# Reordering the Vector engine's per-step work in the graph/routing pipeline, with the rank accumulator moved to another PSUM bank and the low-half weight split cut into pieces

A Trainium2 kernel in raw Bass, reviewed for correctness before it was run.

## The reference

~~~python
import numpy as np
import jax
import jax.numpy as jnp
def _softmax(x, axis=-1):
    return jax.nn.softmax(x, axis=axis)
def _gelu(x):
    return jax.nn.gelu(x, approximate=True)
def _silu(x):
    return jax.nn.silu(x)
def _sigmoid(x):
    return jax.nn.sigmoid(x)
def _layernorm(x, axis=-1, eps=1e-05):
    m = jnp.mean(x, axis=axis, keepdims=True)
    v = jnp.var(x, axis=axis, keepdims=True)
    return (x - m) / jnp.sqrt(v + eps)
def _scatter_add(tgt, idx, src, axis=0):
    return tgt.at[idx].add(src)
def _segment_sum(src, seg, n):
    return jax.ops.segment_sum(src, seg, n)
kernel_name = 'mk_adj_ffn_d1_adj_r2_368e29'
def setup_inputs(seed: int=0):
    np.random.seed(seed)
    _w = jnp.asarray
    def _rec_inputs():
        import jax
        import jax.numpy as jnp
        _gk = jax.random.key(seed)
        x = -0.0002928 + 1 * jax.random.normal(jax.random.fold_in(_gk, 1), (2048, 256), jnp.float32)
        _a = jax.random.bernoulli(jax.random.fold_in(_gk, 2), 0.000976562, (2048, 2048))
        _a = jnp.logical_or(_a, jnp.swapaxes(_a, -1, -2))
        _a = jnp.logical_or(_a, jnp.eye(2048, dtype=bool))
        adj = _a.astype(jnp.int32)
        return (x, adj)
    x, adj = _rec_inputs()
    def _L0_gnn_setup():
        import jax, jax.numpy as jnp
        import numpy as np
        N, D_IN, D_OUT = (4096, 256, 256)
        key = jax.random.key(seed)
        ks = jax.random.split(key, 8)
        scale_in = 1.0 / np.sqrt(D_IN)
        scale_cat = 1.0 / np.sqrt(2 * D_OUT)
        return {'x': jax.random.normal(ks[0], (N, D_IN), dtype=jnp.float32), 'adj': jax.random.randint(ks[1], (N, N), 0, 2, dtype=jnp.int32), 'W_self': jax.random.uniform(ks[2], (D_IN, D_OUT), jnp.float32, -scale_in, scale_in), 'b_self': jax.random.uniform(ks[3], (D_OUT,), jnp.float32, -scale_in, scale_in), 'W_nb': jax.random.uniform(ks[4], (D_IN, D_OUT), jnp.float32, -scale_in, scale_in), 'b_nb': jax.random.uniform(ks[5], (D_OUT,), jnp.float32, -scale_in, scale_in), 'W_comb': jax.random.uniform(ks[6], (2 * D_OUT, D_OUT), jnp.float32, -scale_cat, scale_cat), 'b_comb': jax.random.uniform(ks[7], (D_OUT,), jnp.float32, -scale_cat, scale_cat)}
    _L0_gnn_all = _L0_gnn_setup()
    _L0_gnn_in = {k: v for k, v in _L0_gnn_all.items() if k in ('W_self', 'b_self', 'W_nb', 'b_nb', 'W_comb', 'b_comb')}
    del _L0_gnn_all
    def _L0_ffn_setup():
        import jax, jax.numpy as jnp
        import numpy as np
        B, S, H, I, E, K = (8, 2048, 256, 1024, 8, 2)
        key = jax.random.key(seed)
        ks = jax.random.split(key, 7)
        sH = 1.0 / np.sqrt(H)
        sI = 1.0 / np.sqrt(I)
        return {'x': jax.random.normal(ks[0], (B, S, H), dtype=jnp.float32), 'gate_w': jax.random.uniform(ks[1], (H, E), jnp.float32, -sH, sH), 'gate_b': jnp.zeros((E,), jnp.float32), 'w1': jax.random.uniform(ks[2], (E, H, I), jnp.float32, -sH, sH), 'b1': jax.random.uniform(ks[3], (E, I), jnp.float32, -sH, sH), 'w2': jax.random.uniform(ks[4], (E, I, H), jnp.float32, -sI, sI), 'b2': jax.random.uniform(ks[5], (E, H), jnp.float32, -sI, sI)}
    _L0_ffn_all = _L0_ffn_setup()
    _L0_ffn_in = {k: v for k, v in _L0_ffn_all.items() if k in ('gate_w', 'gate_b', 'w1', 'b1', 'w2', 'b2')}
    del _L0_ffn_all
    return {'x': x, 'adj': adj, 'L0_gnn_W_self': _L0_gnn_in['W_self'], 'L0_gnn_b_self': _L0_gnn_in['b_self'], 'L0_gnn_W_nb': _L0_gnn_in['W_nb'], 'L0_gnn_b_nb': _L0_gnn_in['b_nb'], 'L0_gnn_W_comb': _L0_gnn_in['W_comb'], 'L0_gnn_b_comb': _L0_gnn_in['b_comb'], 'L0_ffn_gate_w': _L0_ffn_in['gate_w'], 'L0_ffn_gate_b': _L0_ffn_in['gate_b'], 'L0_ffn_w1': _L0_ffn_in['w1'], 'L0_ffn_b1': _L0_ffn_in['b1'], 'L0_ffn_w2': _L0_ffn_in['w2'], 'L0_ffn_b2': _L0_ffn_in['b2']}
def reference(x, adj, L0_gnn_W_self, L0_gnn_b_self, L0_gnn_W_nb, L0_gnn_b_nb, L0_gnn_W_comb, L0_gnn_b_comb, L0_ffn_gate_w, L0_ffn_gate_b, L0_ffn_w1, L0_ffn_b1, L0_ffn_w2, L0_ffn_b2):
    import jax
    import jax.numpy as jnp
    def _L0_gnn_ref(x, adj, W_self, b_self, W_nb, b_nb, W_comb, b_comb):
        import jax, jax.numpy as jnp
        import numpy as np
        N, D_IN, D_OUT = (4096, 256, 256)
        mask = (adj > 0).astype(x.dtype)
        deg = jnp.sum(mask, axis=1, keepdims=True)
        agg = mask @ x / jnp.maximum(deg, 1.0)
        self_f = x @ W_self + b_self
        nb_f = agg @ W_nb + b_nb
        combined = jnp.concatenate([self_f, nb_f], axis=-1)
        out = combined @ W_comb + b_comb
        return jax.nn.relu(out)
    def _L0_ffn_ref(x, gate_w, gate_b, w1, b1, w2, b2):
        import jax, jax.numpy as jnp
        import numpy as np
        B, S, H, I, E, K = (8, 2048, 256, 1024, 8, 2)
        gate_probs = jax.nn.softmax(x @ gate_w + gate_b, axis=-1)
        top_v, top_i = jax.lax.top_k(gate_probs, K)
        top_w = jax.nn.softmax(top_v, axis=-1)
        out = jnp.zeros_like(x)
        for e in range(E):
            ce = jnp.sum(jnp.where(top_i == e, top_w, 0.0), axis=-1)
            h = jax.nn.relu(jnp.einsum('bsh,hi->bsi', x, w1[e]) + b1[e])
            ye = jnp.einsum('bsi,ih->bsh', h, w2[e]) + b2[e]
            out = out + ce[..., None] * ye
        return out
    x = x + _L0_gnn_ref(_layernorm(x, axis=-1), adj, L0_gnn_W_self, L0_gnn_b_self, L0_gnn_W_nb, L0_gnn_b_nb, L0_gnn_W_comb, L0_gnn_b_comb)
    x = x + _L0_ffn_ref(_layernorm(x, axis=-1)[None], L0_ffn_gate_w, L0_ffn_gate_b, L0_ffn_w1, L0_ffn_b1, L0_ffn_w2, L0_ffn_b2)[0]
    return x
_drawn_inputs = setup_inputs
def setup_inputs(seed=0):
    import zlib
    import numpy as np
    out = dict(_drawn_inputs(seed))
    spreads = {'L0_ffn_gate_b': (0.0, 0.1)}
    factors = {'L0_gnn_b_self': 3.321, 'L0_gnn_b_nb': 3.139, 'L0_ffn_b1': 5.527, 'L0_ffn_b2': 4.428}
    for name, (base, spread) in spreads.items():
        noise = np.random.default_rng([zlib.crc32(name.encode()), seed]).standard_normal(out[name].shape)
        drawn = base * np.exp(spread * noise) if base else spread * noise
        out[name] = jnp.asarray(drawn.astype(out[name].dtype))
    for name, factor in factors.items():
        out[name] = (out[name] * factor).astype(out[name].dtype)
    return out
~~~

## The kernel before

This version passed the check below.

Parts that the change does not touch are left out, as marked.

~~~python
from contextlib import ExitStack
import concourse.bass as bass
from concourse import mybir
F32 = mybir.dt.float32
F16 = mybir.dt.float16
BF16 = mybir.dt.bfloat16
I32 = mybir.dt.int32
U32 = mybir.dt.uint32
ALU = mybir.AluOpType
ACT = mybir.ActivationFunctionType
AX = mybir.AxisListType.X
RADD = bass.bass_isa.ReduceOp.add
AT = bass.IndirectOffsetOnAxis
P = 128
EPS = 1e-5
TOP_EXP = 15
def wait(eng, sem, value):
    if isinstance(value, int) and value <= 0:
        return
    eng.wait_ge(sem, value)
def gnn_moe_kernel(nc, x, adj, w_self, b_self, w_nb, b_nb, w_comb, b_comb,
                   gate_w, gate_b, w1, b1, w2, b2, out):
    N, D = x.shape
    E, _, I = w1.shape
    KD = D // P
    KI = I // P
    NT = N // P
    HJ = NT // 2
    SLOT_TILES = (2 * N + E * (P - 1)) // P
    BLOCKS = N // P
    ROW = D + 2
    assert NT == 2 * E and BLOCKS * E == P and KD == 2
    hrows = nc.dram_tensor("hrows", [N, ROW], F32, kind="Internal").ap()
    idtab = nc.dram_tensor("idtab", [P, P], I32, kind="Internal").ap()
    idtab_flat = idtab.rearrange("b (s a) -> (b s) a", a=1)
    with ExitStack() as ctx:
        def sb(name, shape, dt):
            return ctx.enter_context(nc.sbuf_tensor(name, shape, dt))
        def psum(name, shape, dt):
            return ctx.enter_context(nc.psum_tensor(name, shape, dt))
        def sem(name):
            return ctx.enter_context(nc.semaphore(name))
# ... lines 43 to 45 left out
        XH = sb("XH", [P, NT, D + 2], F16)
        XL = sb("XL", [P, NT, D], F16)
# ... lines 48 to 59 left out
        NB = E * KI + 2 * KD
# ... lines 61 to 161 left out
        act32 = ws_flat[:, 0:KI * P].rearrange("p (c s) -> p c s", c=KI)
        hid_h = ws_flat[:, 1024:2048].bitcast(F16).rearrange("p (b c s) -> p b c s", b=2, c=KI)
        hid_l = ws_flat[:, 2048:3072].bitcast(F16).rearrange("p (b c s) -> p b c s", b=2, c=KI)
        b2_all = adj_rows[:].rearrange("p u n -> p (u n)").bitcast(F32).rearrange("p (e d) -> p e d", e=E)
        XL_flat = XL[:].rearrange("p t d -> p (t d)")
        mt_flat = maskT[:].rearrange("p u j s -> p (u j s)")
        xg = mt_flat[:, 0:4 * ROW].bitcast(F32).rearrange("p (b d) -> p b d", b=2)
        xgT = mt_flat[:, 2080:3104].rearrange("p (b j s) -> p b j s", b=2, j=4)
        yg = XL_flat[:, 0:1024].bitcast(F32).rearrange("p (b d) -> p b d", b=2)
        y32 = XL_flat[:, 1024:1536].bitcast(F32)
        gate = sb("gate", [P, SLOT_TILES], F32)
        bank = [psum(f"bank{i}", [P, 512], F32) for i in range(8)]
        mask_ps = [bank[i][:].bitcast(BF16).rearrange("p (j s) -> p j s", s=P) for i in range(2)]
        agg_ps = [bank[2], bank[3]]
        deg_ps = bank[4][:, 0:1]
        pre_ps = bank[5]
        hT_ps = bank[6][:, 0:D].rearrange("p (k s) -> p k s", s=P)
        lg_ps = bank[7][:, 0:E]
        rank_ps = bank[4][:, 16:16 + E]
        cnt_ps = bank[7][:, 32:32 + E]
        s_xin = [sem(f"s_xin{g}") for g in range(4)]
        s_wself = sem("s_wself")
        s_wcomb = sem("s_wcomb")
        s_small = sem("s_small")
        s_const = sem("s_const")
        s_set = sem("s_set")
        s_rstd = sem("s_rstd")
        s_xn = sem("s_xn")
        s_xh = sem("s_xh")
        s_xl = sem("s_xl")
        s_setT = sem("s_setT")
        s_setTc = sem("s_setTc")
        s_setP = sem("s_setP")
        s_setPc = sem("s_setPc")
        s_bcols = sem("s_bcols")
        s_bias = sem("s_bias")
        s_b1T = sem("s_b1T")
# ... lines 199 to 206 left out
        s_hst = [sem(f"s_hst{u}") for u in range(2)]
        s_idst = [sem(f"s_idst{u}") for u in range(2)]
        s_tr = [sem("s_trA"), sem("s_trB")]
        s_mask = [sem("s_maskA"), sem("s_maskB")]
        s_agg = sem("s_agg")
        s_deg = sem("s_deg")
        s_rdeg = sem("s_rdeg")
# ... lines 214 to 269 left out
        s_y32 = sem("s_y32")
        s_yg = sem("s_yg")
        s_add = sem("s_add")
        x_t = x.rearrange("(t p) d -> t p d", p=P)
        out_t = out.rearrange("(t p) d -> t p d", p=P)
        adj_t = adj.rearrange("(t p) j -> t p j", p=P)
        hrows_t = hrows.rearrange("(t p) d -> t p d", p=P)
        w1_t = w1.rearrange("e (k p) i -> e p k i", p=P)
        w2_t = w2.rearrange("e (c p) d -> e p c d", p=P)
        def stage_w(u):
            return w_stage[:, u].rearrange("p (k i) -> p k i", k=KD if u == 0 else KI)
        def wsplit(u, e):
            if u == 0:
                hi, lo = W1H[:, e], W1L[:, e]
            else:
                hi, lo = W2S[:, e, :, 0:D], W2S[:, e, :, D:2 * D]
            return hi.rearrange("p a k i -> p (a k) i"), lo.rearrange("p a k i -> p (a k) i")
        ROUTE_LAST = NT + 1
        RANK_LAST = NT + 2
        LAST = NT + 3
        def graph_steps(eng, step):
            for s in range(6):
                step(s, s % 2, s // 2)
            with eng.Fori(0, NT // 2 - 5) as q:
                for u in range(2):
                    step(q * 2 + (6 + u), u, q + 3)
            for s in range(NT - 4, LAST + 1):
                step(s, s % 2, s // 2)
        def is_step(s, lo, hi):
            return not isinstance(s, int) or lo <= s <= hi
        def slot_steps(eng, step, new_round=None, rounds=(SLOT_TILES - 3) // 4, end=SLOT_TILES):
            step(0, 0, 0)
            step(1, 1, 0)
            with eng.Fori(0, rounds) as q:
                if new_round:
                    new_round()
                for j in range(4):
# ... lines 307 to 314 left out
        def _(sp):
# ... lines 316 to 326 left out
            def load_w(i, u, k):
                src = w1_t if u == 0 else w2_t
                e = k
                sp.dma_start(stage_w(u), src[bass.ds(e, 1)].rearrange("a p k i -> p (a k) i")).then_inc(s_w[u], 16)
            load_w(0, 0, 0)
            load_w(1, 1, 0)
            def step(s, u, k):
                if is_step(s, 0, NT - 1):
                    wait(sp, s_h, s - 1)
                    wait(sp, s_x1st[u], 16 * k)
                    sp.dma_start(x1[:, u], x_t[bass.ds(s, 1)].rearrange("t p d -> p (t d)")).then_inc(s_x[u], 16)
                if is_step(s, 1, NT - 2):
                    wait(sp, s_wlo, s)
                    load_w(s + 1, 1 - u, k + u)
                if is_step(s, 1, NT):
                    wait(sp, s_x1, s)
                    sp.dma_start(out_t[bass.ds(s - 1, 1)].rearrange("t p d -> p (t d)"), x1[:, 1 - u]).then_inc(s_x1st[1 - u], 16)
                if is_step(s, 2, ROUTE_LAST):
                    wait(sp, s_hlo, s - 1)
                    wait(sp, s_meta, s - 1)
                    sp.dma_start(hrows_t[bass.ds(s - 2, 1)].rearrange("t p d -> p (t d)"), hrow[:, u]).then_inc(s_hst[u], 16)
            graph_steps(sp, step)
            sp.wait_ge(s_tr[1], NT)
            sp.dma_start(b2_all, b2.rearrange("e d -> (e d)").partition_broadcast(P).rearrange("p (e d) -> p e d", e=E)).then_inc(s_b2, 16)
        @block.gpsimd
        def _(pool):
            for t in (ident_f, ident_b, ident_h):
                pool.memset(t[:], 0.0).then_inc(s_gps, 1)
            pool.memset(before[:], 1.0).then_inc(s_gps, 1)
            pool.memset(zero_ids[:], 0).then_inc(s_gps, 1)
            pool.wait_ge(s_gps, 5)
            pool.dma_start(idtab, zero_ids[:]).then_inc(s_idz, 16)
            def load_adj(s, u):
                pool.dma_start(adj_rows[:, u], adj_t[bass.ds(s, 1)].rearrange("t p j -> p (t j)")).then_inc(s_adj[u], 16)
            load_adj(0, 0)
            load_adj(1, 1)
# ... lines 363 to 365 left out
            pool.affine_select(out=before[:], in_=before[:], compare_op=ALU.is_gt, fill=0.0, base=0,
                               pattern=[[1, P]], channel_multiplier=-1).then_inc(s_const, 1)
            pool.memset(ones_b[:], 1.0).then_inc(s_const, 1)
            pool.memset(XH[:, :, D:D + 2], 1.0).then_inc(s_const, 1)
            pool.memset(chosen_sum[:], 0.0).then_inc(s_const, 1)
            pool.memset(minus_half[:], -0.5).then_inc(s_const, 1)
            pool.iota(iota_e[:], pattern=[[1, E]], base=0, channel_multiplier=0, allow_small_or_imprecise_dtypes=True).then_inc(s_const, 1)
            pool.iota(expert_base[:], pattern=[[N, E]], base=0, channel_multiplier=0, allow_small_or_imprecise_dtypes=True).then_inc(s_const, 1)
            pool.iota(expert_blk[:], pattern=[[BLOCKS, E]], base=0, channel_multiplier=0, allow_small_or_imprecise_dtypes=True).then_inc(s_const, 1)
            pool.iota(iota_p[:], pattern=[[0, 1]], base=0, channel_multiplier=1, allow_small_or_imprecise_dtypes=True).then_inc(s_const, 1)
            pool.iota(iota_f[:], pattern=[[1, P]], base=0, channel_multiplier=0, allow_small_or_imprecise_dtypes=True).then_inc(s_const, 1)
            pool.iota(slot_ids[:].rearrange("p (t c) -> p t c", c=2), pattern=[[2 * P, NT], [1, 2]], base=0, channel_multiplier=2).then_inc(s_const, 1)
            pool.wait_ge(s_const, 14)
            pool.wait_ge(s_set, NT + NT + 1)
# ... lines 380 to 387 left out
            def step(s, u, k):
                if is_step(s, 4, LAST):
                    wait(pool, s_dest, s - 3)
                    pool.nop(nofuse=True)
                    pool.tensor_copy(ids_now[:, u], slot_ids[:, bass.ds((s - 4) * 2, 2)]).then_inc(s_idn, 1)
                    wait(pool, s_idn, s - 3)
                    pool.nop(nofuse=True)
                    for c in range(2):
                        pool.indirect_dma_start(out=idtab_flat, out_offset=AT(ap=dest_i[:, u, c:c + 1], axis=0),
                                                in_=ids_now[:, u, c:c + 1], in_offset=None).then_inc(s_idst[u], 16)
                if is_step(s, 2, ROUTE_LAST):
                    wait(pool, s_hst[u], 16 * (k - 1))
# ... lines 400 to 405 left out
                    pool.nop(nofuse=True)
                    pool.tensor_tensor(halves[:, D:2 * D], h32[:], halves[:, 0:D], ALU.subtract).then_inc(s_hlo, 1)
                if is_step(s, 0, NT - 4):
                    wait(pool, s_tr[1], s + 2)
# ... lines 410 to 420 left out
            for u in range(2):
                pool.wait_ge(s_idst[u], 32 * (NT // 2))
            pool.wait_ge(s_blk, 1)
            pool.indirect_dma_start(out=ids[0:SLOT_TILES, :], out_offset=None, in_=idtab,
# ... lines 425 to 429 left out
            def gather(t, u):
                pool.tensor_copy(src_now[:, u:u + 1], tile_src[:, bass.ds(t, 1)]).then_inc(s_src, 1)
                wait(pool, s_src, t + 1)
                pool.nop(nofuse=True)
# ... lines 434 to 444 left out
            def scatter(t, u):
                pool.tensor_copy(dst_now[:, u:u + 1], tile_dst[:, bass.ds(t, 1)]).then_inc(s_dst, 1)
                wait(pool, s_dst, t + 1)
                pool.nop(nofuse=True)
# ... lines 449 to 452 left out
                pool.indirect_dma_start(out=out, out_offset=AT(ap=dst_now[:, u:u + 1], axis=0),
                                        in_=yg[:, u], in_offset=None, bounds_check=N - 1, oob_is_err=False,
                                        compute_op=ALU.add).then_inc(s_add, 16)
            def step(t, u, k):
                if is_step(t, 0, SLOT_TILES - 4):
# ... lines 458 to 463 left out
        def _(act):
# ... lines 465 to 474 left out
            def step(s, u, k):
                if is_step(s, 1, NT):
                    wait(act, s_agg, s)
                    wait(act, s_pre, s - 1)
                    act.activation(cT[:], agg_ps[1 - u][:].rearrange("p (k s) -> p k s", s=P), ACT.Copy).then_inc(s_ctc, 1)
                    hi, _ = wsplit(1 - u, bass.ds(k if u else k - 1, 1))
                    wait(act, s_scale, s)
                    act.activation(hi, stage_w(1 - u), ACT.Copy,
                                   scale=w_scale[:, bass.ds(s - 1, 1)].bitcast(F32)).then_inc(s_whi, 1)
                if is_step(s, 0, NT - 1):
                    junk, _ = wsplit(u, bass.ds(k, 1))
                    wait(act, s_w[u], 16 * (k + 1))
                    wait(act, s_frc, s - 1)
                    act.activation(junk, stage_w(u), ACT.Square, accum_out=ssq[:, u:u + 1]).then_inc(s_sq, 1)
                if is_step(s, 2, ROUTE_LAST):
                    wait(act, s_ht, s - 1)
                    wait(act, s_lg, s - 2)
                    act.activation(hT[:], hT_ps, ACT.Copy).then_inc(s_htc, 1)
                if is_step(s, 1, NT):
                    wait(act, s_pre, s)
                    wait(act, s_rdeg, s)
                    wait(act, s_prec, s - 1)
                    act.activation(mean_nb[:], pre_ps[:, 0:D], ACT.Copy, scale=rdeg[:, 1 - u:2 - u]).then_inc(s_nb, 1)
                if is_step(s, 2, ROUTE_LAST):
                    wait(act, s_shift, s - 1)
                    act.activation(pexp[:], lshift[:], ACT.Exp, accum_out=psum_e[:]).then_inc(s_pexp, 1)
                    wait(act, s_vdiff, s - 1)
                    act.activation(ediff[:], vdiff[:], ACT.Exp).then_inc(s_ediff, 1)
            graph_steps(act, step)
            act.wait_ge(s_param, 1)
            act.wait_ge(s_wlo, NT)
            act.wait_ge(s_table, 1)
            def step(t, u, k):
# ... lines 508 to 518 left out
        def _(dve):
# ... lines 520 to 529 left out
            dve.wait_ge(s_set, n)
            dve.tensor_scalar(ln_ve[:], ln_mv[:, :, 1], EPS, None, ALU.add).then_inc(s_set, 1)
            n += 1
            dve.wait_ge(s_b1T, 1)
# ... lines 534 to 536 left out
            for i in range(2 * KD):
                dve.tensor_scalar(bias_cols[:, i], ones_b[:], bT[:, E * KI + i:E * KI + i + 1], None, ALU.mult).then_inc(s_bcols, 1)
            dve.wait_ge(s_rstd, 1)
            for g in range(5):
                if g < 4:
                    for t in range(4 * g, 4 * g + 4):
                        ins = dve.tensor_scalar(x0[:, t], x0[:, t], ln_mv[:, t, 0:1], ln_rs[:, t:t + 1], ALU.subtract, ALU.mult)
                        if t % 4 < 3:
                            ins.then_inc(s_set, 1)
                            n += 1
                    ins.then_inc(s_xn, 1)
                if g >= 1:
                    part = slice(4 * g - 4, 4 * g)
                    dve.wait_ge(s_set, n)
                    dve.wait_ge(s_xn, g)
                    dve.wait_ge(s_xh, g)
                    dve.tensor_tensor(XL[:, part], x0[:, part], XH[:, part, 0:D], ALU.subtract).then_inc(s_xl, 1)
            dve.wait_ge(s_setP, 3)
            dve.tensor_tensor(bias[:], bank[6][:, 0:D], bias[:], ALU.add).then_inc(s_bias, 1)
            dve.tensor_tensor(b1sq, bT[:, 0:E * KI], bT[:, 0:E * KI], ALU.mult).then_inc(s_set, 1)
            n += 1
            dve.wait_ge(s_set, n)
            dve.tensor_reduce(b1q[:], b1sq.rearrange("p (e c) -> p e c", e=E), AX, ALU.add).then_inc(s_b1q, 1)
            dve.wait_ge(s_bias, 1)
            GATE = 11
            SLOT = 3
            LN = 2
            def mask(s, u):
                for half in range(2):
                    wait(dve, s_tr[half], s + 1)
                    wait(dve, s_agg, s - 1)
                    dve.tensor_scalar(maskT[:, u, HJ * half:HJ * (half + 1)], mask_ps[half], 0.0, None,
                                      ALU.is_gt).then_inc(s_mask[half], 1)
            mask(0, 0)
            def step(s, u, k):
                o = 1 - u
                if is_step(s, 1, NT):
                    col = bass.ds(s - 1, 1)
                    wait(dve, s_fro, s)
                    dve.tensor_scalar(half_exp[:, col], fro_now[:, o:o + 1].bitcast(I32), 24, None, ALU.logical_shift_right).then_inc(s_scl, 1)
                    wait(dve, s_scl, s)
                    dve.tensor_scalar(w_scale[:, col], half_exp[:, col], -float(2 ** 23), float((189 + TOP_EXP) * 2 ** 23),
                                      ALU.mult, ALU.add).then_inc(s_scale, 1)
                    dve.tensor_copy(fro[:, col], fro_now[:, o:o + 1]).then_inc(s_frc, 1)
                if is_step(s, 2, ROUTE_LAST):
                    wait(dve, s_rs, s - 1)
                    wait(dve, s_ht, s - 2)
                    wait(dve, s_hlo, s - 2)
                    dve.tensor_scalar(h32[:], x1[:, u], mv2[:, u, 0:1], rs2[:, u:u + 1], ALU.subtract, ALU.mult).then_inc(s_h, 1)
                if is_step(s, 1, NT):
                    wait(dve, s_agg, s)
                    wait(dve, s_rank, s - 3)
                    wait(dve, s_nb, s - 2)
                    dve.tensor_scalar(deg[:, o:o + 1], deg_ps, 1.0, None, ALU.max).then_inc(s_deg, 1)
                    wait(dve, s_deg, s)
                    dve.reciprocal(rdeg[:, o:o + 1], deg[:, o:o + 1]).then_inc(s_rdeg, 1)
                if is_step(s, 4, LAST):
                    r, base = s - 4, (s - 4) * SLOT
                    wait(dve, s_rank, r + 1)
                    dve.tensor_tensor(place[:], rank_ps, expert_base[:], ALU.add).then_inc(s_slot, 1)
                    dve.tensor_tensor(chosen_sum[:], chosen_sum[:], chosen[:, u], ALU.add).then_inc(s_slot, 1)
                    wait(dve, s_slot, base + 1)
                    for c in range(2):
                        ins = dve.tensor_tensor_reduce(pjunk[:, c], place[:], pick[:, u, c], 1.0, 0.0, ALU.mult, ALU.add, dest[:, c:c + 1])
                    ins.then_inc(s_slot, 1)
                    wait(dve, s_slot, base + 3)
                    wait(dve, s_idst[u], 32 * (k - 2))
                    dve.tensor_copy(dest_i[:, u], dest[:]).then_inc(s_dest, 1)
                if is_step(s, 0, NT - 2):
                    mask(s + 1, o)
                if is_step(s, 1, NT):
                    hi, lo = wsplit(o, bass.ds(k if u else k - 1, 1))
                    wait(dve, s_whi, s)
                    dve.scalar_tensor_tensor(out=lo, in0=stage_w(o),
                                             scalar=w_scale[:, bass.ds(s - 1, 1)].bitcast(F32),
                                             in1=hi,
                                             op0=ALU.mult, op1=ALU.subtract).then_inc(s_wlo, 1)
                    c, base = s - 1, (s - 1) * LN
                    wait(dve, s_nb, c + 1)
                    dve.tensor_tensor(pre[:], mean_nb[:], pre_ps[:, D:2 * D], ALU.add).then_inc(s_prec, 1)
                    wait(dve, s_prec, c + 1)
                    wait(dve, s_x[o], 16 * (k + u))
                    dve.scalar_tensor_tensor(out=x1[:, o], in0=pre[:], scalar=0.0, in1=x1[:, o],
                                             op0=ALU.max, op1=ALU.add).then_inc(s_x1, 1)
                    wait(dve, s_x1, c + 1)
                    dve.bn_stats(st2[:], x1[:, o]).then_inc(s_ln, 1)
                    wait(dve, s_ln, base + 1)
                    dve.nop(nofuse=True)
                    dve.bn_aggr(mv2[:, o], st2[:]).then_inc(s_ln, 1)
                    wait(dve, s_ln, base + 2)
                    dve.tensor_scalar(ve2[:, o:o + 1], mv2[:, o, 1:2], EPS, None, ALU.add).then_inc(s_ve, 1)
                if is_step(s, 2, ROUTE_LAST):
                    r = s - 2
                    base = r * GATE
                    wait(dve, s_lg, r + 1)
                    dve.tensor_tensor(lg[:], lg_ps, gb[:], ALU.add).then_inc(s_lgc, 1)
                    wait(dve, s_lgc, r + 1)
                    dve.tensor_reduce(lmax[:], lg[:], AX, ALU.max).then_inc(s_gate, 1)
                    wait(dve, s_gate, base + 1)
                    dve.tensor_scalar(lshift[:], lg[:], lmax[:], None, ALU.subtract).then_inc(s_shift, 1)
                    wait(dve, s_pexp, r + 1)
                    dve.reciprocal(prec[:], psum_e[:]).then_inc(s_gate, 1)
                    wait(dve, s_gate, base + 2)
                    dve.tensor_scalar(prob[:], pexp[:], prec[:], None, ALU.mult).then_inc(s_gate, 1)
                    wait(dve, s_gate, base + 3)
                    dve.nop(nofuse=True)
                    dve.max(top[:], prob[:]).then_inc(s_gate, 1)
                    wait(dve, s_gate, base + 4)
                    dve.tensor_tensor(vdiff[:], top[:, 1:2], top[:, 0:1], ALU.subtract).then_inc(s_vdiff, 1)
                    dve.max_index(top_i[:], top[:], prob[:]).then_inc(s_gate, 1)
                    wait(dve, s_gate, base + 5)
                    dve.tensor_copy(top_f[:], top_i[:, 0:2]).then_inc(s_gate, 1)
                    wait(dve, s_gate, base + 6)
                    for c in range(2):
                        dve.tensor_scalar(pick[:, u, c], iota_e[:], top_f[:, c:c + 1], None, ALU.is_equal).then_inc(s_gate, 1)
                    wait(dve, s_gate, base + 8)
                    wait(dve, s_rank, r - 1)
                    dve.tensor_tensor(chosen[:, u], pick[:, u, 0], pick[:, u, 1], ALU.add).then_inc(s_chosen, 1)
                    wait(dve, s_ediff, r + 1)
                    dve.tensor_scalar(eplus[:], ediff[:], 1.0, None, ALU.add).then_inc(s_gate, 1)
                    wait(dve, s_gate, base + 9)
                    dve.reciprocal(gate0[:], eplus[:]).then_inc(s_gate, 1)
                    wait(dve, s_gate, base + 10)
                    wait(dve, s_hst[u], 16 * (k - 1))
                    meta = hrow[:, u, D:ROW]
                    dve.tensor_copy(meta[:, 0:1], gate0[:]).then_inc(s_gate, 1)
                    dve.scalar_tensor_tensor(out=meta[:, 1:2], in0=ediff[:], scalar=-1.0, in1=gate0[:],
                                             op0=ALU.add, op1=ALU.mult).then_inc(s_meta, 1)
            graph_steps(dve, step)
            dve.wait_ge(s_cnt, 1)
            n = 0
            def link(ins):
                nonlocal n
                ins.then_inc(s_tab, 1)
                n += 1
                dve.wait_ge(s_tab, n)
            link(dve.tensor_copy(cnt[:], cnt_ps))
            link(dve.tensor_scalar(cnt_i[:], cnt[:], float(P - 1), None, ALU.add))
            link(dve.tensor_scalar(tiles_i[:], cnt_i[:], 7, None, ALU.logical_shift_right))
            link(dve.tensor_copy(ntile[:], tiles_i[:]))
            src = ntile[:]
            for i, d in enumerate((1, 2, 4)):
                link(dve.tensor_copy(pfx[:, i, 0:d], src[:, 0:d]))
                link(dve.tensor_tensor(pfx[:, i, d:E], src[:, d:E], src[:, 0:E - d], ALU.add))
                src = pfx[:, i]
            link(dve.tensor_tensor(start_t[:], src, ntile[:], ALU.subtract))
            link(dve.tensor_scalar(past[:], src, iota_p[:], None, ALU.is_le))
            link(dve.scalar_tensor_tensor(out=owns[:], in0=start_t[:], scalar=iota_p[:], in1=past[:], op0=ALU.is_le, op1=ALU.subtract))
            link(dve.tensor_scalar(local[:], start_t[:], iota_p[:], -1.0, ALU.subtract, ALU.mult))
            link(dve.tensor_tensor(blk[:], local[:], expert_blk[:], ALU.add))
            link(dve.scalar_tensor_tensor(out=left[:], in0=local[:], scalar=-float(P), in1=cnt[:], op0=ALU.mult, op1=ALU.add))
            for i, t in enumerate((blk, left, iota_e)):
                link(dve.tensor_tensor_reduce(tjunk[:, i], t[:], owns[:], 1.0, 0.0, ALU.mult, ALU.add, tcol[:, i:i + 1]))
            dve.tensor_copy(blk_i[:], tcol[:, 0:1]).then_inc(s_blk, 1)
            dve.wait_ge(s_b1f, 1)
            m = 0
            def plink(ins):
                nonlocal m
                ins.then_inc(s_prm, 1)
                m += 1
# ... lines 697 to 709 left out
            hs = h_scale[:].bitcast(F32)
            dve.tensor_tensor(biasA[:], b1T, hs.unsqueeze(2).to_broadcast([P, E, KI]), ALU.mult).then_inc(s_param, 1)
            dve.wait_ge(s_ids, 16)
            R = SLOT_TILES
# ... lines 714 to 717 left out
            link(dve.tensor_scalar(beyond[0:R, :], iota_f[0:R, :], tcol[0:R, 1:2], 2.0 * N, ALU.is_ge, ALU.mult))
            dve.tensor_tensor(tok_f[0:R, 1], tok_f[0:R, 0], beyond[0:R, :], ALU.add).then_inc(s_tokf, 1)
            dve.wait_ge(s_tabT, 1)
            link(dve.tensor_copy(tile_src[:], bank[4][:, 0:R]))
# ... lines 722 to 726 left out
            def rows_turned(t, u):
# ... lines 728 to 731 left out
                dve.scalar_tensor_tensor(out=gate[:, bass.ds(t, 1)], in0=meta[:, 1:2], scalar=tile_choice[:, bass.ds(t, 1)],
                                         in1=meta[:, 0:1], op0=ALU.mult, op1=ALU.add).then_inc(s_wsel, 1)
            def rows_out(t, u):
                e = dve.value_load(tile_expert[0:1, bass.ds(t, 1)], min_val=0, max_val=E - 1)
                wait(dve, s_mm2, t + 1)
                wait(dve, s_yg, t)
                dve.scalar_tensor_tensor(out=y32, in0=bank[5 + u][:, D:2 * D], scalar=scaleY[:, bass.ds(e, 1)],
                                         in1=b2_all[:, bass.ds(e, 1)].rearrange("p a d -> p (a d)"),
                                         op0=ALU.mult, op1=ALU.add).then_inc(s_ylo, 1)
                wait(dve, s_ylo, t + 1)
                dve.scalar_tensor_tensor(out=y32, in0=bank[5 + u][:, 0:D], scalar=scaleY[:, bass.ds(e, 1)],
                                         in1=y32, op0=ALU.mult, op1=ALU.add).then_inc(s_y32, 1)
                wait(dve, s_y32, t + 1)
                wait(dve, s_wsel, t + 1)
                if not isinstance(t, int) or t >= 2:
                    wait(dve, s_add, (t - 1) * 16)
                dve.tensor_scalar(yg[:, u], y32, gate[:, bass.ds(t, 1)], None, ALU.mult).then_inc(s_yg, 1)
            rows_turned(0, 0)
            def step(t, u, k):
                for half in range(2):
# ... lines 752 to 755 left out
                    wait(dve, s_hidh[half], t + 1)
                    dve.tensor_tensor(hid_l[:, u, part], act32[:, part], hid_h[:, u, part], ALU.subtract).then_inc(s_hidl[half], 1)
                    if half == 0 and is_step(t, 0, SLOT_TILES - 2):
                        rows_turned(t + 1, 1 - u)
# ... lines 760 to 764 left out
        def _(pe):
# ... lines 766 to 790 left out
            def transpose_rows(s, u, k):
                wait(pe, s_adj[u], 16 * (k + 1))
                for half in range(2):
                    wait(pe, s_mask[half], s)
                    for j in range(HJ):
                        at = (half * HJ + j) * P
                        ins = pe.transpose(mask_ps[half][:, j], adj_rows[:, u, at:at + P], ident_b[:])
                    ins.then_inc(s_tr[half], 1)
            def aggregate(s, u, half):
                for j in range(HJ * half, HJ * (half + 1)):
                    if isinstance(s, int) and s == 0 and j % 4 == 0:
                        pe.wait_ge(s_xl, j // 4 + 1)
                    for kd in range(KD):
                        cols = slice(kd * P, (kd + 1) * P)
                        pe.matmul(agg_ps[u][:, cols], XH[:, j, cols], maskT[:, u, j], start=(j == 0 and kd == 0), stop=False)
                        pe.matmul(agg_ps[u][:, cols], XL[:, j, cols], maskT[:, u, j], start=False, stop=(j == NT - 1 and kd == KD - 1))
            transpose_rows(0, 0, 0)
            def step(s, u, k):
                if is_step(s, 0, NT - 1):
                    wait(pe, s_mask[0], s + 1)
                    wait(pe, s_ctc, s - 1)
                    aggregate(s, u, 0)
                if is_step(s, 0, NT - 2):
                    transpose_rows(s + 1, 1 - u, k + u)
                if is_step(s, 0, NT - 1):
                    wait(pe, s_mask[1], s + 1)
                    aggregate(s, u, 1)
                    for kd in range(KD):
                        cols = slice(kd * P, (kd + 1) * P)
                        dst = agg_ps[u][:, D + kd * P:D + (kd + 1) * P]
                        pe.matmul(dst, XH[:, bass.ds(s, 1), cols].rearrange("p a d -> p (a d)"), ident_h[:], start=True, stop=False)
                        ins = pe.matmul(dst, XL[:, bass.ds(s, 1), cols].rearrange("p a d -> p (a d)"), ident_h[:], start=False, stop=True)
                    wait(pe, s_rdeg, s)
                    wait(pe, s_dest, s - 3)
                    for j in range(NT):
                        ins = pe.matmul(deg_ps, maskT[:, u, j], XH[:, j, D:D + 1], start=(j == 0), stop=(j == NT - 1))
                    ins.then_inc(s_agg, 1)
                if is_step(s, 3, RANK_LAST):
                    wait(pe, s_chosen, s - 2)
                    wait(pe, s_dest, s - 3)
                    pe.matmul(rank_ps, before[:], chosen[:, 1 - u], start=True, stop=False)
                    pe.matmul(rank_ps, ones_b[:], chosen_sum[:], start=False, stop=True).then_inc(s_rank, 1)
                if is_step(s, 2, ROUTE_LAST):
                    wait(pe, s_h, s - 1)
                    wait(pe, s_htc, s - 2)
                    for kd in range(KD):
                        ins = pe.transpose(hT_ps[:, kd], h32[:, kd * P:(kd + 1) * P], ident_f[:])
                    ins.then_inc(s_ht, 1)
                if is_step(s, 1, NT):
                    wait(pe, s_ctc, s)
                    wait(pe, s_prec, s - 1)
                    for kd in range(KD):
                        pe.matmul(pre_ps[:, 0:D], cT[:, kd], wn_prod[:, kd], start=(kd == 0), stop=(kd == KD - 1))
                    for kd in range(KD):
                        pe.matmul(pre_ps[:, D:2 * D], cT[:, KD + kd], ws_prod[:, kd], start=(kd == 0), stop=False)
                    pe.matmul(pre_ps[:, D:2 * D], ident_f[:], bias[:], start=False, stop=True).then_inc(s_pre, 1)
                if is_step(s, 2, ROUTE_LAST):
                    wait(pe, s_htc, s - 1)
                    wait(pe, s_lgc, s - 2)
                    for kd in range(KD):
                        ins = pe.matmul(lg_ps, hT[:, kd], gw[:, kd], start=(kd == 0), stop=(kd == KD - 1))
                    ins.then_inc(s_lg, 1)
            graph_steps(pe, step)
            pe.wait_ge(s_dest, NT)
            pe.matmul(cnt_ps, ones_b[:], chosen_sum[:], start=True, stop=True).then_inc(s_cnt, 1)
            pe.wait_ge(s_tokf, 1)
            R = SLOT_TILES
            for i in range(3):
                pe.transpose(bank[4][:, 64 * i:64 * i + R], tok_f[0:R, i], ident_f[0:R, 0:R])
            pe.transpose(bank[4][0:1, 192:192 + R], tcol[0:R, 2:3], ident_f[0:R, 0:R]).then_inc(s_tabT, 1)
            def turn_rows(t, u, k):
                wait(pe, s_xg[u], 16 * (k + 1))
                wait(pe, s_xgc, t)
                for j in range(4):
                    ins = pe.transpose(bank[0][:, 64 * j:64 * (j + 1)].bitcast(F16), xg[:, u, j * 64:(j + 1) * 64].bitcast(F16), ident_h[:])
                ins.then_inc(s_xgT, 1)
            def expert_of(t):
                return pe.value_load(tile_expert[0:1, bass.ds(t, 1)], min_val=0, max_val=E - 1)
            def up(e, t, u, c):
                if c == 0:
# ... lines 871 to 874 left out
                for kd in range(KD):
                    cols = slice(c * P, (c + 1) * P)
                    hi = W1H[:, bass.ds(e, 1), kd, cols].rearrange("p a i -> p (a i)")
                    lo = W1L[:, bass.ds(e, 1), kd, cols].rearrange("p a i -> p (a i)")
                    pe.matmul(dst, hi, xgT[:, u, kd], start=(kd == 0), stop=False)
                    pe.matmul(dst, hi, xgT[:, u, KD + kd], start=False, stop=False)
# ... lines 881 to 883 left out
            def down(e, t, u, c):
# ... lines 885 to 892 left out
                if c == KI - 1:
                    ins.then_inc(s_mm2, 1)
            pe.wait_ge(s_wlo, NT)
            pe.wait_ge(s_table, 1)
            turn_rows(0, 0, 0)
# ... lines 898 to 916 left out
_INS = ['x', 'adj', 'L0_gnn_W_self', 'L0_gnn_b_self', 'L0_gnn_W_nb', 'L0_gnn_b_nb', 'L0_gnn_W_comb', 'L0_gnn_b_comb',
        'L0_ffn_gate_w', 'L0_ffn_gate_b', 'L0_ffn_w1', 'L0_ffn_b1', 'L0_ffn_w2', 'L0_ffn_b2']
_OUTS = [((2048, 256), 'float32')]
def kernel(**inputs):
# ... lines 921 to 926 left out
    for name in _INS:
        a = _np.ascontiguousarray(inputs[name])
        arrays[f"in_{name}_dram"] = a
        args.append(nc.dram_tensor(f"in_{name}_dram", a.shape, _mybir.dt.from_np(a.dtype), kind="ExternalInput").ap())
    for i, (shape, dtype) in enumerate(_OUTS):
        dt = _mybir.dt.from_np(_np.dtype(dtype))
        args.append(nc.dram_tensor(f"out_{i}_dram", shape, dt, kind="ExternalOutput").ap())
# ... lines 934 to 938 left out
~~~

## The change

The change shortens the dependent chain of each graph step. The degree reciprocal is computed in the step that produces it, slot placement runs one step earlier and interleaved with routing, and the low-half weight split becomes eight pieces that fill the gaps between dependent Vector instructions. `rank_ps` moves from the degree bank to the logits bank, so the degree matmuls and the degree read no longer wait on rank and destination work. On the Tensor engine the rank matmuls now sit just before the logits matmuls.

~~~diff
--- before.py
+++ after.py
@@ -176,9 +176,9 @@
         deg_ps = bank[4][:, 0:1]
         pre_ps = bank[5]
         hT_ps = bank[6][:, 0:D].rearrange("p (k s) -> p k s", s=P)
         lg_ps = bank[7][:, 0:E]
-        rank_ps = bank[4][:, 16:16 + E]
+        rank_ps = bank[7][:, 16:16 + E]
         cnt_ps = bank[7][:, 32:32 + E]
         s_xin = [sem(f"s_xin{g}") for g in range(4)]
         s_wself = sem("s_wself")
         s_wcomb = sem("s_wcomb")
@@ -284,9 +284,9 @@
             else:
                 hi, lo = W2S[:, e, :, 0:D], W2S[:, e, :, D:2 * D]
             return hi.rearrange("p a k i -> p (a k) i"), lo.rearrange("p a k i -> p (a k) i")
         ROUTE_LAST = NT + 1
-        RANK_LAST = NT + 2
+        SLOT_LAST = NT + 2
         LAST = NT + 3
         def graph_steps(eng, step):
             for s in range(6):
                 step(s, s % 2, s // 2)
@@ -560,8 +560,10 @@
             dve.wait_ge(s_bias, 1)
             GATE = 11
             SLOT = 3
             LN = 2
+            PIECES = 8
+            PIECE = KD * I // PIECES
             def mask(s, u):
                 for half in range(2):
                     wait(dve, s_tr[half], s + 1)
                     wait(dve, s_agg, s - 1)
@@ -582,87 +584,111 @@
                     wait(dve, s_rs, s - 1)
                     wait(dve, s_ht, s - 2)
                     wait(dve, s_hlo, s - 2)
                     dve.tensor_scalar(h32[:], x1[:, u], mv2[:, u, 0:1], rs2[:, u:u + 1], ALU.subtract, ALU.mult).then_inc(s_h, 1)
-                if is_step(s, 1, NT):
-                    wait(dve, s_agg, s)
-                    wait(dve, s_rank, s - 3)
-                    wait(dve, s_nb, s - 2)
-                    dve.tensor_scalar(deg[:, o:o + 1], deg_ps, 1.0, None, ALU.max).then_inc(s_deg, 1)
-                    wait(dve, s_deg, s)
-                    dve.reciprocal(rdeg[:, o:o + 1], deg[:, o:o + 1]).then_inc(s_rdeg, 1)
-                if is_step(s, 4, LAST):
-                    r, base = s - 4, (s - 4) * SLOT
-                    wait(dve, s_rank, r + 1)
-                    dve.tensor_tensor(place[:], rank_ps, expert_base[:], ALU.add).then_inc(s_slot, 1)
-                    dve.tensor_tensor(chosen_sum[:], chosen_sum[:], chosen[:, u], ALU.add).then_inc(s_slot, 1)
-                    wait(dve, s_slot, base + 1)
-                    for c in range(2):
-                        ins = dve.tensor_tensor_reduce(pjunk[:, c], place[:], pick[:, u, c], 1.0, 0.0, ALU.mult, ALU.add, dest[:, c:c + 1])
-                    ins.then_inc(s_slot, 1)
-                    wait(dve, s_slot, base + 3)
-                    wait(dve, s_idst[u], 32 * (k - 2))
-                    dve.tensor_copy(dest_i[:, u], dest[:]).then_inc(s_dest, 1)
                 if is_step(s, 0, NT - 2):
                     mask(s + 1, o)
+                if is_step(s, 0, NT - 1):
+                    wait(dve, s_agg, s + 1)
+                    wait(dve, s_nb, s - 1)
+                    dve.tensor_scalar(deg[:, u:u + 1], deg_ps, 1.0, None, ALU.max).then_inc(s_deg, 1)
+                    wait(dve, s_deg, s + 1)
+                    dve.reciprocal(rdeg[:, u:u + 1], deg[:, u:u + 1]).then_inc(s_rdeg, 1)
+                pieces = 0
+                def low_pieces(n):
+                    nonlocal pieces
+                    if not is_step(s, 1, NT):
+                        return
+                    hi, lo = wsplit(o, bass.ds(k if u else k - 1, 1))
+                    if pieces == 0:
+                        wait(dve, s_whi, s)
+                    for i in range(pieces, min(pieces + n, PIECES)):
+                        blk, at = divmod(i * PIECE, stage_w(o).shape[2])
+                        at = slice(at, at + PIECE)
+                        ins = dve.scalar_tensor_tensor(out=lo[:, blk, at], in0=stage_w(o)[:, blk, at],
+                                                       scalar=w_scale[:, bass.ds(s - 1, 1)].bitcast(F32),
+                                                       in1=hi[:, blk, at], op0=ALU.mult, op1=ALU.subtract)
+                        pieces = i + 1
+                        if pieces == PIECES:
+                            ins.then_inc(s_wlo, 1)
                 if is_step(s, 1, NT):
-                    hi, lo = wsplit(o, bass.ds(k if u else k - 1, 1))
-                    wait(dve, s_whi, s)
-                    dve.scalar_tensor_tensor(out=lo, in0=stage_w(o),
-                                             scalar=w_scale[:, bass.ds(s - 1, 1)].bitcast(F32),
-                                             in1=hi,
-                                             op0=ALU.mult, op1=ALU.subtract).then_inc(s_wlo, 1)
                     c, base = s - 1, (s - 1) * LN
+                    low_pieces(1)
                     wait(dve, s_nb, c + 1)
                     dve.tensor_tensor(pre[:], mean_nb[:], pre_ps[:, D:2 * D], ALU.add).then_inc(s_prec, 1)
                     wait(dve, s_prec, c + 1)
                     wait(dve, s_x[o], 16 * (k + u))
                     dve.scalar_tensor_tensor(out=x1[:, o], in0=pre[:], scalar=0.0, in1=x1[:, o],
                                              op0=ALU.max, op1=ALU.add).then_inc(s_x1, 1)
                     wait(dve, s_x1, c + 1)
                     dve.bn_stats(st2[:], x1[:, o]).then_inc(s_ln, 1)
+                    low_pieces(1)
                     wait(dve, s_ln, base + 1)
                     dve.nop(nofuse=True)
                     dve.bn_aggr(mv2[:, o], st2[:]).then_inc(s_ln, 1)
+                    low_pieces(1)
                     wait(dve, s_ln, base + 2)
                     dve.tensor_scalar(ve2[:, o:o + 1], mv2[:, o, 1:2], EPS, None, ALU.add).then_inc(s_ve, 1)
-                if is_step(s, 2, ROUTE_LAST):
-                    r = s - 2
-                    base = r * GATE
+                routes, slots = is_step(s, 2, ROUTE_LAST), is_step(s, 3, SLOT_LAST)
+                r, g = s - 2, (s - 2) * GATE
+                if slots:
+                    wait(dve, s_rank, s - 2)
+                    dve.tensor_tensor(place[:], rank_ps, expert_base[:], ALU.add).then_inc(s_slot, 1)
+                if routes:
                     wait(dve, s_lg, r + 1)
                     dve.tensor_tensor(lg[:], lg_ps, gb[:], ALU.add).then_inc(s_lgc, 1)
+                if slots:
+                    dve.tensor_tensor(chosen_sum[:], chosen_sum[:], chosen[:, o], ALU.add).then_inc(s_slot, 1)
+                if routes:
                     wait(dve, s_lgc, r + 1)
                     dve.tensor_reduce(lmax[:], lg[:], AX, ALU.max).then_inc(s_gate, 1)
-                    wait(dve, s_gate, base + 1)
+                if slots:
+                    wait(dve, s_slot, (s - 3) * SLOT + 2)
+                    for c in range(2):
+                        ins = dve.tensor_tensor_reduce(pjunk[:, c], place[:], pick[:, o, c], 1.0, 0.0, ALU.mult, ALU.add, dest[:, c:c + 1])
+                    ins.then_inc(s_slot, 1)
+                if routes:
+                    wait(dve, s_gate, g + 1)
                     dve.tensor_scalar(lshift[:], lg[:], lmax[:], None, ALU.subtract).then_inc(s_shift, 1)
+                if slots:
+                    wait(dve, s_slot, (s - 3) * SLOT + 3)
+                    wait(dve, s_idst[o], 32 * (k - 2 + u))
+                    dve.tensor_copy(dest_i[:, o], dest[:]).then_inc(s_dest, 1)
+                low_pieces(1)
+                if routes:
                     wait(dve, s_pexp, r + 1)
                     dve.reciprocal(prec[:], psum_e[:]).then_inc(s_gate, 1)
-                    wait(dve, s_gate, base + 2)
+                    low_pieces(1)
+                    wait(dve, s_gate, g + 2)
                     dve.tensor_scalar(prob[:], pexp[:], prec[:], None, ALU.mult).then_inc(s_gate, 1)
-                    wait(dve, s_gate, base + 3)
+                    low_pieces(1)
+                    wait(dve, s_gate, g + 3)
                     dve.nop(nofuse=True)
                     dve.max(top[:], prob[:]).then_inc(s_gate, 1)
-                    wait(dve, s_gate, base + 4)
+                    low_pieces(1)
+                    wait(dve, s_gate, g + 4)
                     dve.tensor_tensor(vdiff[:], top[:, 1:2], top[:, 0:1], ALU.subtract).then_inc(s_vdiff, 1)
                     dve.max_index(top_i[:], top[:], prob[:]).then_inc(s_gate, 1)
-                    wait(dve, s_gate, base + 5)
+                    low_pieces(1)
+                    wait(dve, s_gate, g + 5)
                     dve.tensor_copy(top_f[:], top_i[:, 0:2]).then_inc(s_gate, 1)
-                    wait(dve, s_gate, base + 6)
+                    wait(dve, s_ediff, r + 1)
+                    dve.tensor_scalar(eplus[:], ediff[:], 1.0, None, ALU.add).then_inc(s_gate, 1)
+                    wait(dve, s_gate, g + 6)
                     for c in range(2):
                         dve.tensor_scalar(pick[:, u, c], iota_e[:], top_f[:, c:c + 1], None, ALU.is_equal).then_inc(s_gate, 1)
-                    wait(dve, s_gate, base + 8)
+                    wait(dve, s_gate, g + 7)
+                    dve.reciprocal(gate0[:], eplus[:]).then_inc(s_gate, 1)
+                    wait(dve, s_gate, g + 9)
                     wait(dve, s_rank, r - 1)
                     dve.tensor_tensor(chosen[:, u], pick[:, u, 0], pick[:, u, 1], ALU.add).then_inc(s_chosen, 1)
-                    wait(dve, s_ediff, r + 1)
-                    dve.tensor_scalar(eplus[:], ediff[:], 1.0, None, ALU.add).then_inc(s_gate, 1)
-                    wait(dve, s_gate, base + 9)
-                    dve.reciprocal(gate0[:], eplus[:]).then_inc(s_gate, 1)
-                    wait(dve, s_gate, base + 10)
+                    wait(dve, s_gate, g + 10)
                     wait(dve, s_hst[u], 16 * (k - 1))
                     meta = hrow[:, u, D:ROW]
                     dve.tensor_copy(meta[:, 0:1], gate0[:]).then_inc(s_gate, 1)
                     dve.scalar_tensor_tensor(out=meta[:, 1:2], in0=ediff[:], scalar=-1.0, in1=gate0[:],
                                              op0=ALU.add, op1=ALU.mult).then_inc(s_meta, 1)
+                low_pieces(PIECES)
             graph_steps(dve, step)
             dve.wait_ge(s_cnt, 1)
             n = 0
             def link(ins):
@@ -820,17 +846,11 @@
                         dst = agg_ps[u][:, D + kd * P:D + (kd + 1) * P]
                         pe.matmul(dst, XH[:, bass.ds(s, 1), cols].rearrange("p a d -> p (a d)"), ident_h[:], start=True, stop=False)
                         ins = pe.matmul(dst, XL[:, bass.ds(s, 1), cols].rearrange("p a d -> p (a d)"), ident_h[:], start=False, stop=True)
                     wait(pe, s_rdeg, s)
-                    wait(pe, s_dest, s - 3)
                     for j in range(NT):
                         ins = pe.matmul(deg_ps, maskT[:, u, j], XH[:, j, D:D + 1], start=(j == 0), stop=(j == NT - 1))
                     ins.then_inc(s_agg, 1)
-                if is_step(s, 3, RANK_LAST):
-                    wait(pe, s_chosen, s - 2)
-                    wait(pe, s_dest, s - 3)
-                    pe.matmul(rank_ps, before[:], chosen[:, 1 - u], start=True, stop=False)
-                    pe.matmul(rank_ps, ones_b[:], chosen_sum[:], start=False, stop=True).then_inc(s_rank, 1)
                 if is_step(s, 2, ROUTE_LAST):
                     wait(pe, s_h, s - 1)
                     wait(pe, s_htc, s - 2)
                     for kd in range(KD):
@@ -843,8 +863,14 @@
                         pe.matmul(pre_ps[:, 0:D], cT[:, kd], wn_prod[:, kd], start=(kd == 0), stop=(kd == KD - 1))
                     for kd in range(KD):
                         pe.matmul(pre_ps[:, D:2 * D], cT[:, KD + kd], ws_prod[:, kd], start=(kd == 0), stop=False)
                     pe.matmul(pre_ps[:, D:2 * D], ident_f[:], bias[:], start=False, stop=True).then_inc(s_pre, 1)
+                if is_step(s, 3, SLOT_LAST):
+                    wait(pe, s_chosen, s - 2)
+                    wait(pe, s_dest, s - 3)
+                    wait(pe, s_lgc, s - 2)
+                    pe.matmul(rank_ps, before[:], chosen[:, 1 - u], start=True, stop=False)
+                    pe.matmul(rank_ps, ones_b[:], chosen_sum[:], start=False, stop=True).then_inc(s_rank, 1)
                 if is_step(s, 2, ROUTE_LAST):
                     wait(pe, s_htc, s - 1)
                     wait(pe, s_lgc, s - 2)
                     for kd in range(KD):
~~~

## The check

The check is the build for the chip, then a run in the instruction-level simulator with its race detector on. The run must end, and the outputs must be finite and agree with the reference within bounds. The ways it can end:

A. it passes
B. a data race: two accesses to the same memory (SBUF, PSUM or DRAM) that nothing orders, a PSUM bank conflict among them
C. a semaphore race: a wait that different increments can meet, or an increment or clear that is not ordered with a wait and can change what the wait sees
D. deadlock or hang: instructions wait on each other for ever, whether the build finds the cycle, the simulator stops, or the run times out
E. NaN or inf turns up in an output or on the way
F. wrong values: finite, but they differ from the reference by more than the check allows
G. a read of memory that was never written or still holds another tile's data, or an access out of bounds
H. the build refuses the kernel: no space, an operand or instruction that the hardware rules do not allow, or a check of the builder such as low-precision accumulation
I. the chip stops the program with an error

## The review, before the run

Sizes: NT=16, KD=2, KI=8, ROUTE_LAST=17, SLOT_LAST=18, LAST=19. The `Fori` covers s=6..11.

**Bank 7, shared by `lg_ps` (columns 0:8) and `rank_ps` (16:24).** This place deserves the least trust.
- Rank write against the earlier logits read is closed. The new `wait(pe, s_lgc, s - 2)` covers the read in DVE step s-1.
- Rank write against the earlier `place` read is closed by `wait(pe, s_dest, s - 3)`.
- Logits write against the `place` read of the same step is open. At step s, PE issues the rank matmuls (`s_rank` becomes s-2), then waits only `s_htc >= s-1` and `s_lgc >= s-2`, then writes `lg_ps`.
- DVE reads `rank_ps` at step s after `wait(dve, s_rank, s - 2)`. It signals `s_slot`, which PE never waits on, and `s_dest`, which PE next tests at step s+1.
- ACT's `s_htc` for step s follows `s_ht`, which PE raises before the rank matmuls. It does not follow `place`.
- With s=6: rank raises `s_rank` to 4. PE needs `s_htc>=5` and `s_lgc>=4`, and both can hold already. So the logits write and the DVE read of the same bank, all quadrants, are unordered.

The columns are disjoint, so the values survive. The Trainium skill's PSUM page makes the hazard one of bank and quadrant, not address. The old code respected that in bank 4: `wait(dve, s_rank, s - 3)` before the degree read and `wait(pe, s_dest, s - 3)` before the degree matmuls served only this purpose. The move has no counterpart before the logits matmuls. In time PE will usually finish the logits before DVE reaches `place`, but no semaphore says so.

**Accumulation bits.** Rank's two matmuls and logits' two matmuls are each contiguous on PE. A later `start=True` clears bits of a finished group, not its data. Safe.

**Bank 4.** Only degree remains in the loop. `wait(pe, s_rdeg, s)` covers the previous read, and `wait(dve, s_agg, s + 1)` covers the write. Safe.

**`rdeg`.** DVE step s writes column u after `s_nb >= s-1`, the last reader of that column. ACT step s+1 reads it after `s_rdeg >= s+1`. Safe.

**Slots.** There are three `s_slot` increments per step, base (s-3)*3, with waits at +2 and +3. `s_dest` counts 16 over s=3..18, matching `pe.wait_ge(s_dest, NT)` and Pool's s-3 at s=19. `dest_i[:, o]` is the buffer Pool reads at the next step. The wait `32 * (k - 2 + u)` gives 32 at both s=5 and s=6, exactly the scatters of Pool steps 4 and 5. `ids_now` reuse stays covered through `s_dest`.

**`chosen`, `chosen_sum`, `pick`.** Rank at step s needs DVE step s-1's update, given by `s_dest >= s-3`. DVE rewrites the sum only after `s_rank`. `chosen[:, u]` is rewritten after `s_rank >= r-1`, its last PE reader. The reduces read `pick[:, o]`, written one step earlier.

**`s_gate`.** Order is lmax 1, prec 2, prob 3, top 4, index 5, top_f 6, eplus 7, picks 8–9, gate0 10, meta 11. Every wait names its producer or a later one, and the total is still 11.

**Weight pieces.** PIECE=256. Blocks divide as 2×4 for w1 and 8×1 for w2, with matching shapes. A full step issues 3+1+4=8 pieces; s=1 issues 4 and then the rest at the end. `s_wlo` rises once per step, 16 in all. The last piece in Vector order guards the stage reload.

**Deadlock.** DVE step s needs PE step s only up to the degree matmul, whose DVE inputs come from step s-1. The later `s_wlo` delays loads for ACT step s+1. The scatter wait reaches back to Pool step s-1. No cycle was found in the visible code.

**Numerics.** The arithmetic is unchanged; only order and piece size differ. Uninitialised reads: none seen.

Chances: A 22%, B 68%, C 2%, D 3%, E 0.5%, F 1.5%, G 0.5%, H 2%, I 0.5%.

Forecast: B

## The result

The version failed with a data race.

~~~text
PsumBankConflict: PSUM bank conflict (core 0): DVE READ(bank7) and the earlier PE WRITE(bank7) both use PSUM bank 7, partitions 0-31, and nothing orders them: the earlier instruction is PE instruction #462 and engine DVE is only synchronized with PE instructions through #460. Two engines may not access one 2048-byte PSUM bank within the same 32-partition quadrant at the same time, reads included and whether or not their bytes overlap (here partitions 0-127 on PE and 0-127 on DVE): the bank is one single-ported RAM per partition and the hardware does not arbitrate. On trn2 the NEFF runs to completion and NRT reports TRAINIUM_NC_ERROR_TYPE_PSUM_COLLISION (NRT_EXEC_COMPLETED_WITH_ERR, code 1004), a colliding read can return corrupted data and a colliding Activation or DVE write is mostly dropped; measured for every pairing of a PE write, an Activation read or write and a DVE read or write in one block, clean across quadrants and across banks. Order the two with a semaphore wait, or put them on different banks. (neuron-cc's scheduler fences such pairs, in a pass concourse does not run; Tile serializes the accesses to each PSUM bank.)
Prior Instruction I-4071 :  PE Matmult out=[dt.float32@bank7_set:[[512, 128], [1, 8]]] in=[dt.float32@gw_set+8:[[16, 128], [1, 8]], dt.float32@hT_set+128:[[256, 128], [1, 128]]] start_tensor_calc=False stop_tensor_calc=True tile_size=(128, 128) tile_position=(0, 0)  update:S[s_lg]++1
Current Instruction I-2021 : DVE TensorTensor wait:S[s_rank]>=1 out=[dt.float32@place_set:[[8, 128], [1, 8]]] in=[dt.float32@bank7_set+16:[[512, 128], [1, 8]], dt.float32@expert_base_set:[[8, 128], [1, 8]]] op=AluOpType.add  update:S[s_slot]++1
~~~

## The repair

A later version passed the same check. Against the failing version:

~~~diff
--- before.py
+++ after.py
@@ -624,23 +624,24 @@
                     low_pieces(1)
                     wait(dve, s_ln, base + 1)
                     dve.nop(nofuse=True)
                     dve.bn_aggr(mv2[:, o], st2[:]).then_inc(s_ln, 1)
                     low_pieces(1)
                     wait(dve, s_ln, base + 2)
                     dve.tensor_scalar(ve2[:, o:o + 1], mv2[:, o, 1:2], EPS, None, ALU.add).then_inc(s_ve, 1)
                 routes, slots = is_step(s, 2, ROUTE_LAST), is_step(s, 3, SLOT_LAST)
                 r, g = s - 2, (s - 2) * GATE
+                if routes:
+                    wait(dve, s_lg, r + 1)
                 if slots:
                     wait(dve, s_rank, s - 2)
                     dve.tensor_tensor(place[:], rank_ps, expert_base[:], ALU.add).then_inc(s_slot, 1)
                 if routes:
-                    wait(dve, s_lg, r + 1)
                     dve.tensor_tensor(lg[:], lg_ps, gb[:], ALU.add).then_inc(s_lgc, 1)
                 if slots:
                     dve.tensor_tensor(chosen_sum[:], chosen_sum[:], chosen[:, o], ALU.add).then_inc(s_slot, 1)
                 if routes:
                     wait(dve, s_lgc, r + 1)
                     dve.tensor_reduce(lmax[:], lg[:], AX, ALU.max).then_inc(s_gate, 1)
                 if slots:
                     wait(dve, s_slot, (s - 3) * SLOT + 2)
                     for c in range(2):
~~~

## Which parts matter

Each of these was run through the same check:

- only the part of the repair at lines 633 to 633 (from `if slots:`) of the failing version: passed the check
- only the part of the repair at lines 637 to 637 (from `wait(dve, s_lg, r + 1)`) of the failing version: failed with a data race, as before

## Why

**The fault.** `rank_ps` moved from bank 4 to bank 7, where `lg_ps` lives. In each PE step that runs both, the rank matmuls now come just before the logits matmuls. On DVE, `place` reads `rank_ps` under this wait alone:

`wait(dve, s_rank, s - 2)`

The wait covers PE up to the rank matmul that raises `s_rank`. It says nothing about the logits matmuls that follow on PE.

**Which trip.** The message shows the read waiting on `S[s_rank]>=1`, so s - 2 = 1 and s = 3, one of the unrolled steps. The PE write takes `gw` and `hT` at kd = 1, writes columns 0 to 7 of bank 7 and raises `s_lg`.

It must be the logits of PE step 3. Those of step 2 are covered because DVE step 2 waited on `s_lg`. Those of step 4 cannot have started: PE needs `s_lgc >= 2` there, and DVE raises that only after `place` of step 3.

**Order of events at s = 3.**
1. PE runs the two rank matmuls, and `s_rank` becomes 1.
2. PE waits for `s_htc >= 2` and `s_lgc >= 1`. Neither depends on DVE's `place` of step 3. PE then writes `lg_ps` with two matmuls, the second raising `s_lg` to 2.
3. DVE, released by `s_rank`, reads columns 16 to 23 of the same bank. Its `wait(dve, s_lg, r + 1)` comes only after that read.

Steps 2 and 3 are unordered. The message's numbers fit: if #460 is the second rank matmul, #461 and #462 are the logits pair. That reading is an inference. The columns are disjoint, but the conflict is judged by bank and quadrant.

**Why the version before passed.** Rank shared bank 4 with the degree column, and waits kept the engines apart there. `wait(dve, s_rank, s - 3)` stood before the degree read, and `wait(pe, s_dest, s - 3)` before the degree matmuls. The change removed these with the move and added `wait(pe, s_lgc, s - 2)` before rank. That wait protects the older logits read, but not `place` from the new logits write.

**The repair.** It puts `wait(dve, s_lg, r + 1)`, under `if routes:`, ahead of the `place` read. At s = 3 that is `s_lg >= 2`, so both bank 7 writes of PE step 3 are done before either DVE read.

PE's next write to the bank is the rank pair of step 4. It waits on `s_dest >= 1` and `s_lgc >= 2`, both raised after the step 3 reads. At s = 18 there are no logits, so `s_rank` alone suffices. No cycle arises, because the logits matmuls of a step need nothing from that step's `place`.

The part runs decide which lines count. Adding the early wait alone passed. Deleting the later wait alone failed as before, so that deletion only removes a wait that has become redundant. The early wait is a cure, since it creates the missing order. The piece splitting, the earlier slots and the reordered `s_gate` values stay as they were in the failing version.

**Not settled.** The report shows missing order, not that the two accesses met in time. What the earlier wait costs in speed was not measured.

## On a chip

It can do harm. By the Trainium skill's page "PSUM — Partial Sum Buffer", a PE write and a VectorE read in one bank and quadrant that meet in time raise `PSUM_COLLISION`, end with status 1004 and can give the reader wrong data even at disjoint columns, so `place` and the scatter destinations could be wrong. Whether the two meet in time on a chip was not run.

## The review in hindsight

The review named the right letter and the right pair. The deciding step was to list every PE wait between the rank matmuls and the logits write, and to find that none follows `place`: PE "waits only `s_htc >= s-1` and `s_lgc >= s-2`, then writes `lg_ps`". It also saw that the removed waits in bank 4 had served exactly this purpose.

One sentence about this pair is wrong: "The columns are disjoint, so the values survive." The PSUM page it cites next says that colliding reads mostly return wrong data, disjoint columns included. The remark that PE "will usually finish the logits before DVE reaches `place`" has no count or timing behind it. The deadlock note is also wrong that "DVE step s needs PE step s only up to the degree matmul": DVE step s also waits for `s_rank >= s-2` and `s_lg >= s-1`, which PE step s raises after its degree matmuls.

It worked the trip s = 6, while the report came at s = 3, where the same order holds. It looked for the missing guard on PE, before the logits matmuls. The wait needed already stood just after the `place` read on DVE, and moving it up was enough.

## What to carry to other kernels

When a PSUM region moves into a bank that another region uses, list every access to that bank by each engine in code order, and find what orders each pair on different engines that share a 32-partition quadrant; disjoint columns do not help. A semaphore raised by one matmul does not cover later matmuls of the same engine into the same bank. If the reader already waits for the last of those writes, moving that wait ahead of its first read of the bank can be the fix; check that those writes depend on nothing the reader does after the moved wait, and that the next writes to the bank wait for the reads.
